# Forward pass of a five-layer graph neural network on 2048 nodes

A Trainium2 kernel in raw Bass, and a series of changes to it. Each change is traced through the code, then its result is given.

The kernel gives each engine its own block and orders the engines with hand-written semaphores. Node features pass through five layers in `NCH` = 4 chunks of `TPC` = 4 tiles of 128 rows. In layers 0, 1, 2 and 4 the sync engine's `load_x` brings a chunk into `xr`, the vector engine's `post` adds the residual and normalises it in place, and `store_x` writes it to `x_after` or `out`. Layer 3 loads nothing: `residual` copies from `pb[T1_BANK]` into `xr`, `normed` writes `hl`, and the sync engine stores `hl` to `h_parts`, from which `x_hi` and `x_lo` are loaded for layer 4. Every one of these stores adds 16 to `s_xout[q]`, four per layer, so the count stands at 64, 128, 192, 256 and 320 after layers 0 to 4, and the waits on it are set by this count.

## The inputs

The reference program's inputs, by name, type and shape:

~~~text
x: float32 [2048, 512]
src: int32 [34816]
dst: int32 [34816]
edge_attr_64: float32 [34816, 64]
edge_weight: float32 [34816]
L0_gnn_weight: float32 [512, 512]
L0_gnn_self_weight: float32 [512, 512]
L0_gnn_bn_gamma: float32 [512]
L0_gnn_bn_beta: float32 [512]
L1_gnn_W_l: float32 [512, 512]
L1_gnn_b_l: float32 [512]
L1_gnn_W_r: float32 [512, 512]
L1_gnn_gamma: float32 [512]
L1_gnn_beta: float32 [512]
L2_gnn_u: float32 [1, 16]
L2_gnn_W1: float32 [576, 1024]
L2_gnn_b1: float32 [1024]
L2_gnn_W2: float32 [1024, 512]
L2_gnn_b2: float32 [512]
L3_gnn_W1_0: float32 [512, 512]
L3_gnn_W1_1: float32 [512, 512]
L3_gnn_b1: float32 [512]
L3_gnn_gamma: float32 [512]
L3_gnn_beta: float32 [512]
L3_gnn_W2_0: float32 [512, 512]
L3_gnn_W2_1: float32 [512, 512]
L3_gnn_b2: float32 [512]
~~~

## The kernel

This version passes the check below. Parts that the changes do not touch are left out, as marked.

~~~python
from contextlib import contextmanager
import concourse.bass as bass
from concourse import mybir
FP32 = mybir.dt.float32
FP16 = mybir.dt.float16
BF16 = mybir.dt.bfloat16
I32 = mybir.dt.int32
U32 = mybir.dt.uint32
ALU = mybir.AluOpType
ACT = mybir.ActivationFunctionType
AX = mybir.AxisListType
P = 128
N, D, E = 2048, 512, 34816
HID, EDGE_IN = 1024, 64
NT = N // P
FT = D // P
HT = HID // P
CW = 512
NCH = N // CW
TPC = CW // P
EDGE_TILES = E // P
LOT = 16
LOTS = EDGE_TILES // LOT
KEYS = NT * NT
ST = 2 * TPC + 1
STEPS = NCH * NT
SLOT_TILES = STEPS * ST
GROUP = 3
GROUPS = ST // GROUP
OH_RING = 4
REC = 6
AW_RING = 4
ZERO_COLS = 2048
ZERO_DMAS = SLOT_TILES * EDGE_IN // ZERO_COLS
NORM_AFTER_LOTS = 2
EPS = 1e-5
SLOPE = 0.01
class Chain:
    def __init__(self, engine, sem):
        self.engine, self.sem, self.base, self.n = engine, sem, 0, 0
    def link(self, instruction):
        instruction.then_inc(self.sem, 1)
        self.n += 1
        self.engine.wait_ge(self.sem, self.base + self.n)
    def settle(self):
        self.engine.wait_ge(self.sem, self.base + self.n)
    @contextmanager
    def loop(self, times, per):
        start = self.base + self.n
        with self.engine.Fori(0, times) as i:
            self.base, self.n = start + i * per, 0
            yield i
            assert self.n == per, (self.n, per)
        self.base, self.n = start + times * per, 0
    def mark(self, instruction):
        instruction.then_inc(self.sem, 1)
        self.n += 1
def gnn_kernel(nc, x, src, dst, edge_attr, edge_weight, w0, self_w, bn_g, bn_b, wl, bl, wr, g1, be1,
               w1, b1, w2, b2, c1a, c1b, c1bias, ln_g, ln_b, c2a, c2b, c2bias, out, dbg=()):
    rec_table = nc.dram_tensor("rec_table", (P * SLOT_TILES, REC), BF16, kind="Internal").ap()
    attr_table = nc.dram_tensor("attr_table", (P * SLOT_TILES, EDGE_IN), FP32, kind="Internal").ap()
    x_after = [nc.dram_tensor(f"x_after_{i}", (N, D), FP32, kind="ExternalOutput" if dbg else "Internal").ap() for i in range(3)]
    h_parts = nc.dram_tensor("h_parts", (NT, P, 2, D), FP16, kind="Internal").ap()
    KB = 1024
    at = [(nc.sbuf_base + 31) // 32 * 32]
    def region(kb):
        start = at[0]
        at[0] += int(kb * KB)
        assert at[0] <= nc.sbuf_top, at[0] - nc.sbuf_top
        return start
    def sb(name, shape, dt, offset):
        return nc.alloc_sbuf_tensor_at(name, shape, dt, offset=offset)
# ... lines 73 to 75 left out
    def small(name, shape, dt):
        size = {FP32: 4, I32: 4, U32: 4, FP16: 2, BF16: 2}[dt]
        for n in shape[1:]:
            size *= n
        start = at[0]
        at[0] += (size + 31) // 32 * 32
        assert at[0] <= nc.sbuf_top, at[0] - nc.sbuf_top
        return sb(name, shape, dt, start)
# ... lines 84 to 132 left out
    at_parts = sb("at_parts", [P, 2, ST, 2, EDGE_IN], FP16, r_wa + 8 * KB + 4608)
    at_in = sb("at_in", [P, 2, ST, EDGE_IN], FP32, r_wb + 8 * KB)
    e2T = sb("e2T", [P, N], FP32, r_e2)
    diag = sb("diag", [P, NT, P], FP32, r_agg)
    w1_sb = sb("w1_sb", [P, 4, HID], FP32, r_wa)
    w1e_sb = sb("w1e_sb", [P, HID], FP32, r_wa + 16 * KB)
    w2_sb = sb("w2_sb", [P, HT, D], FP32, r_wb)
    h_ring = sb("h_ring", [P, 4, CW], FP32, r_agg)
    c1_sb = sb("c1_sb", [P, 2, 4, D], FP32, r_wa)
    lng_sb = sb("lng_sb", [P, D], FP32, r_wa + 16 * KB)
    lnb_sb = sb("lnb_sb", [P, D], FP32, r_wa + 18 * KB)
    c2_sb = sb("c2_sb", [P, 2, 4, D], FP32, r_wb)
    hl = sb("hl", [P, TPC, 2, D], FP16, r_e2)
    ident = small("ident", [P, P], FP32)
    iota = small("iota", [P, KEYS], BF16)
    ones16 = small("ones16", [P, P], FP16)
    ones32 = small("ones32", [P, P], FP32)
    cols = {n: small(n + "_c", [P, 4], FP32) for n in ("bn_g", "bn_b", "bl", "g1", "be1", "b2", "c1bias", "c2bias")}
    b1_sb = small("b1_c", [P, HT], FP32)
    bn_st = small("bn_st", [P, FT, NCH, 6], FP32)
    bn_mv = small("bn_mv", [P, FT, 2], FP32)
    bn_sc = small("bn_sc", [P, FT], FP32)
    bn_bi = small("bn_bi", [P, FT], FP32)
    ln_st = small("ln_st", [P, 6], FP32)
    ln_mv = small("ln_mv", [P, 2, 2], FP32)
    ln_v, ln_r, ln_u = (small(n, [P, 2], FP32) for n in ("ln_v", "ln_r", "ln_u"))
    bn_v, bn_u = (small(n, [P, FT], FP32) for n in ("bn_v", "bn_u"))
    deg = small("deg", [P, NT], FP32)
    dinv = small("dinv", [P, NT], FP32)
    dpos = small("dpos", [P, NT], FP32)
    deg_v, deg_u = (small(n, [P, NT], FP32) for n in ("deg_v", "deg_u"))
    pb = [nc.alloc_psum_tensor(f"bank{i}", [P, 512], FP32) for i in range(8)]
    RANK_BANK, T1_BANK, T2_BANK = 4, 6, 7
    S = {n: nc.alloc_semaphore(n) for n in (
        "ld_edges ld_w0 ld_x ld_self ld_par ld_recs ld_l1 ld_l2 ld_c1 ld_c2 hl_loaded init_rec init_attr "
        "inverse_ready root_ready iota_ready ident_ready tri_ready pads_ready mats_ready dve pool act "
        "key_oh_ready rank_mm ranked slots_ready rec_sent attr_sent0 attr_sent1 stage_ld0 stage_ld1 "
        "zc_ready ortho_full ortho_free squares_ready norm_ready s_scaled oh_ready oh_used adj_evac "
        "agg_step agg_full agg_copied dense_full dense_copied bn_ready z_ready y_ready t1_full t1_free normed t2_full "
        "t2_done split_done deg_full deg_done at_high at_split at_used at_oh_ready e2_done diag_ready diag_full diag_done "
        "h_full h_ready y_step at_in0 at_in1").split()}
    s_xin = [nc.alloc_semaphore(f"xin_{q}") for q in range(TPC)]
    s_xout = [nc.alloc_semaphore(f"xout_{q}") for q in range(TPC)]
    def tile_no(layer, ch, q=0):
        return layer * NT + ch * TPC + q
    def ccols(ch):
        return bass.ds(ch * CW, CW)
    ROOT_NORM, ROOT_NORM2, ROOT_BN, ROOT_DEG = 0, 1, (2, 20), 19
    ROOT_LN = (3, 21, 37, 53, 69)
    LOADS = {0: 0, 1: 1, 2: 2, 4: 3}
    attr_rows = attr_table.rearrange("(p s) r -> p (s r)", p=P)
    with nc.allow_non_contiguous_dma("parameters by column"), nc.Block() as block:
        @block.sync
        def _(sp):
            sp.dma_start(src_i[:], src.rearrange("(p c) -> p c", p=P)).then_inc(S["ld_edges"], 16)
            sp.dma_start(dst_i[:], dst.rearrange("(p c) -> p c", p=P)).then_inc(S["ld_edges"], 16)
            sp.dma_start(w_e[:], edge_weight.rearrange("(p c) -> p c", p=P)).then_inc(S["ld_edges"], 16)
            sp.dma_start(w0_sb[:], w0.rearrange("(i p) d -> p i d", p=P)).then_inc(S["ld_w0"], 16)
            sp.wait_ge(S["pads_ready"], 3)
            sp.dma_start(rec_table.rearrange("(p s) r -> p (s r)", p=P),
                         pad[:].rearrange("p s r -> p (s r)")).then_inc(S["init_rec"], 16)
            sp.dma_start(x0[:], x.rearrange("(t p) d -> p t d", p=P)).then_inc(S["ld_x"], 16)
            sp.dma_start(self_sb[:], self_w.rearrange("(i p) d -> p i d", p=P)).then_inc(S["ld_self"], 16)
            for name, vec in (("bn_g", bn_g), ("bn_b", bn_b), ("bl", bl), ("g1", g1), ("be1", be1),
                              ("b2", b2), ("c1bias", c1bias), ("c2bias", c2bias)):
                sp.dma_start(cols[name][:], vec.rearrange("(f p) -> p f", p=P)).then_inc(S["ld_par"], 16)
            sp.dma_start(b1_sb[:], b1.rearrange("(f p) -> p f", p=P)).then_inc(S["ld_par"], 16)
            for i in range(ZERO_DMAS):
                sp.dma_start(attr_rows[:, i * ZERO_COLS:(i + 1) * ZERO_COLS], zeros[:]).then_inc(S["init_attr"], 16)
            sp.wait_ge(S["init_attr"], 16 * ZERO_DMAS)
            sp.wait_ge(S["rec_sent"], 16 * EDGE_TILES)
            sp.dma_start(recs[:].rearrange("p s r -> p (s r)"),
                         rec_table.rearrange("(p s) r -> p (s r)", p=P)).then_inc(S["ld_recs"], 16)
            def load_x(layer, source, ch, so_far):
                for q in range(TPC):
                    sp.wait_ge(s_xout[q], 16 * (so_far * NCH) + 16 * ch)
                for q in range(TPC):
                    t = tile_no(layer, ch if layer < 4 else 0, q)
                    sp.wait_ge(S["t2_full"], t + 1)
                    sp.wait_ge(S["split_done"], t + 1)
                    sp.dma_start(xr[:, q, :], source[bass.ds((ch * TPC + q) * P, P), :]).then_inc(s_xin[q], 16)
            def store_x(layer, to, ch):
                for q in range(TPC):
                    sp.wait_ge(S["normed"], tile_no(layer, ch, q) + 1)
                    sp.dma_start(to[bass.ds((ch * TPC + q) * P, P), :], xr[:, q, :]).then_inc(s_xout[q], 16)
            def stored(so_far):
                for q in range(TPC):
                    sp.wait_ge(s_xout[q], 16 * so_far * NCH)
            sp.sem_inc(S["t2_full"], TPC)
            sp.sem_inc(S["split_done"], TPC)
            sp.sem_inc(S["at_split"], 2)
            sp.wait_ge(S["oh_ready"], STEPS * GROUPS)
            with sp.Fori(0, NCH) as ch:
                load_x(0, x, ch, 0)
                store_x(0, x_after[0], ch)
            stored(1)
            sp.dma_start(wl_sb[:], wl.rearrange("(i p) d -> p i d", p=P)).then_inc(S["ld_l1"], 16)
            sp.dma_start(wr_sb[:], wr.rearrange("(i p) d -> p i d", p=P)).then_inc(S["ld_l1"], 16)
            for u in range(2):
                sp.wait_ge(S[f"attr_sent{u}"], 16 * LOT * ((LOTS + 1 - u) // 2))
            with sp.Fori(0, STEPS // 2) as i:
                for u in range(2):
                    sp.wait_ge(S["at_split"], i * 2 + u + 1)
                    sp.dma_start(at_in[:, u, :, :].rearrange("p s r -> p (s r)"),
                                 attr_rows[:, bass.ds((i * 2 + u) * (ST * EDGE_IN), ST * EDGE_IN)]
                                 ).then_inc(S[f"at_in{u}"], 16)
            with sp.Fori(0, NCH) as ch:
                load_x(1, x_after[0], ch, 1)
                store_x(1, x_after[1], ch)
            stored(2)
            sp.dma_start(w1_sb[:], w1[0:D, :].rearrange("(i p) d -> p i d", p=P)).then_inc(S["ld_l2"], 16)
            for half in range(2):
                sp.dma_start(w1e_sb[half * EDGE_IN:(half + 1) * EDGE_IN, :], w1[D:D + EDGE_IN, :]).then_inc(S["ld_l2"], 16)
            sp.dma_start(w2_sb[:], w2.rearrange("(i p) d -> p i d", p=P)).then_inc(S["ld_l2"], 16)
            with sp.Fori(0, NCH) as ch:
                load_x(2, x_after[1], ch, 2)
                store_x(2, x_after[2], ch)
            stored(3)
            for i, w in enumerate((c1a, c1b)):
                sp.dma_start(c1_sb[:, i, :, :], w.rearrange("(i p) d -> p i d", p=P)).then_inc(S["ld_c1"], 16)
            for tile, vec in ((lng_sb, ln_g), (lnb_sb, ln_b)):
                sp.dma_start(tile[:], vec.rearrange("(a d) -> a d", a=1).to_broadcast([P, D])).then_inc(S["ld_c1"], 16)
            for i, w in enumerate((c2a, c2b)):
                sp.dma_start(c2_sb[:, i, :, :], w.rearrange("(i p) d -> p i d", p=P)).then_inc(S["ld_c2"], 16)
            with sp.Fori(0, NCH) as ch:
                for q in range(TPC):
                    sp.wait_ge(S["split_done"], tile_no(3, ch, q) + 1 + TPC)
                    sp.dma_start(h_parts[bass.ds(ch * TPC + q, 1), :, :, :].rearrange("a p b d -> (a p) b d"),
                                 hl[:, q, :, :]).then_inc(s_xout[q], 16)
            for q in range(TPC):
                sp.wait_ge(s_xout[q], 16 * 4 * NCH)
            sp.wait_ge(S["agg_full"], 2 * NCH)
            for i, tile in enumerate((x_hi, x_lo)):
                sp.dma_start(tile[:], h_parts[:, :, i, :].rearrange("t p d -> p t d")).then_inc(S["hl_loaded"], 16)
            with sp.Fori(0, NCH) as ch:
                load_x(4, x_after[2], ch, 4)
                store_x(4, out, ch)
            stored(5)
        @block.gpsimd
        def _(pool):
            chain = Chain(pool, S["pool"])
            nc.gpsimd.memset(zeros[:], 0.0).then_inc(S["pads_ready"], 1)
            nc.gpsimd.memset(pad[:], 0.0).then_inc(S["pads_ready"], 1)
            pool.wait_ge(S["pads_ready"], 2)
            nc.gpsimd.memset(pad[:, :, 0:2], -1.0).then_inc(S["pads_ready"], 1)
            nc.gpsimd.iota(iota[:], pattern=[[1, KEYS]], base=0, channel_multiplier=0,
                           allow_small_or_imprecise_dtypes=True).then_inc(S["iota_ready"], 1)
            chain.link(nc.gpsimd.memset(tri[:], 1.0))
            nc.gpsimd.affine_select(out=no_tri[:], in_=tri[:], compare_op=ALU.is_ge, fill=0.0, base=0,
                                    pattern=[[-1, P]], channel_multiplier=1).then_inc(S["tri_ready"], 1)
            pool.wait_ge(S["tri_ready"], 1)
            nc.gpsimd.affine_select(out=tri[:], in_=tri[:], compare_op=ALU.is_gt, fill=0.0, base=0,
                                    pattern=[[1, P]], channel_multiplier=-1).then_inc(S["tri_ready"], 1)
            chain.link(nc.gpsimd.memset(ident[:], 0.0))
            nc.gpsimd.affine_select(out=ident[:], in_=ident[:], compare_op=ALU.not_equal, fill=1.0, base=0,
                                    pattern=[[-1, P]], channel_multiplier=1).then_inc(S["ident_ready"], 1)
            nc.gpsimd.memset(ones16[:], 1.0).then_inc(S["ident_ready"], 1)
            nc.gpsimd.memset(ones32[:], 1.0).then_inc(S["ident_ready"], 1)
            pool.wait_ge(S["init_rec"], 16)
            for c in range(EDGE_TILES):
                if c % LOT == 0:
                    pool.wait_ge(S["slots_ready"], c // LOT + 1)
                pool.indirect_dma_start(out=rec_table, out_offset=bass.IndirectOffsetOnAxis(ap=slot[:, c:c + 1], axis=0),
                                        in_=rec[:, c, :], in_offset=None).then_inc(S["rec_sent"], 16)
            pool.wait_ge(S["init_attr"], 16 * ZERO_DMAS)
            attr_in = edge_attr.rearrange("(p c) r -> p c r", p=P)
            for lot in range(LOTS):
                u = lot % 2
                if lot >= 2:
                    pool.wait_ge(S[f"attr_sent{u}"], 16 * LOT * (lot // 2))
                pool.dma_start(stage[:, u, :, :], attr_in[:, lot * LOT:(lot + 1) * LOT, :]).then_inc(S[f"stage_ld{u}"], 16)
                pool.wait_ge(S[f"stage_ld{u}"], 16 * (lot // 2 + 1))
                for j in range(LOT):
                    c = lot * LOT + j
                    pool.indirect_dma_start(
                        out=attr_table, out_offset=bass.IndirectOffsetOnAxis(ap=slot[:, c:c + 1], axis=0),
                        in_=stage[:, u, j, :], in_offset=None).then_inc(S[f"attr_sent{u}"], 16)
            with pool.Fori(0, STEPS // 2) as i:
                for u in range(2):
                    pool.wait_ge(S["at_high"], i * 2 + u + 1)
                    nc.gpsimd.tensor_tensor(at_parts[:, u, :, 1, :], at_in[:, u, :, :], at_parts[:, u, :, 0, :],
                                            ALU.subtract).then_inc(S["at_split"], 1)
        @block.scalar
        def _(act):
            act.wait_ge(S["ident_ready"], 3)
            for m, v in ((eps_i, EPS), (mhalf_i, -0.5), (threehalf_i, 1.5)):
                nc.scalar.activation(m[:], ident[:], ACT.Copy, scale=v).then_inc(S["mats_ready"], 1)
            done = [0]
            def evac(to, scale=1.0, shape=None):
                n = done[0]
                bank = pb[n % 4][:] if shape is None else pb[n % 4][:].rearrange("p (a b) -> p a b", a=shape)
                act.wait_ge(S["ortho_full"], n + 1)
                done[0] += 1
                nc.scalar.activation(to, bank, ACT.Copy, scale=scale).then_inc(S["ortho_free"], 1)
            def evac_x0(t):
                evac(featT[:, :, t * P:(t + 1) * P], shape=FT)
            for i in range(4):
                evac(zcT[:, :, i * P:(i + 1) * P], shape=4)
            for i in range(4):
                evac(s_n[:, i, :])
                act.wait_ge(S["ortho_free"], done[0])
                nc.scalar.activation(sq_junk[:], s_n[:, i, :], ACT.Square, accum_out=sq_sum[:, i:i + 1]
                                     ).then_inc(S["squares_ready"], 1)
                act.wait_ge(S["squares_ready"], i + 1)
            done[0] += 1
            def root(no, to, inverse):
                act.wait_ge(S["inverse_ready"], no + 1)
                nc.scalar.activation(to, inverse, ACT.Sqrt).then_inc(S["root_ready"], 1)
# ... lines 341 to 360 left out
            for i in range(4):
                evac(t_sb[:, i, :], scale=s_rrn[:])
            act.sem_inc(S["adj_evac"], 2)
            act.sem_inc(S["agg_step"], AW_RING)
            act.sem_inc(S["dense_copied"], 4)
            act.sem_inc(S["y_step"], 4)
            act.sem_inc(S["h_ready"], 2)
            with act.Fori(0, NCH) as ch:
                for t in range(NT):
# ... lines 370 to 379 left out
            def features_to_ybuf(layer, ch, func, ready):
                act.wait_ge(S["t1_full"], tile_no(layer, ch) + TPC)
                for f in range(FT):
                    last = nc.scalar.activation(ybuf[:, f, :], featT[:, f, ccols(ch)], func,
                                                scale=bn_sc[:, f:f + 1], bias=bn_bi[:, f:f + 1])
                last.then_inc(S[ready], 1)
            def transposed_back(layer, ch):
                for q in range(TPC + 1):
                    if q < TPC:
                        root(ch * TPC + ROOT_LN[layer] + q, ln_r[:, q % 2:q % 2 + 1], ln_u[:, q % 2:q % 2 + 1])
                    if q == 0 or layer == 4:
                        continue
                    q -= 1
                    act.wait_ge(S["t2_full"], tile_no(layer, ch, q) + 1 + TPC)
                    nc.scalar.activation(featT[:, :, bass.ds((ch * TPC + q) * P, P)],
                                         pb[T2_BANK][:].rearrange("p (a b) -> p a b", a=FT),
                                         ACT.Copy).then_inc(S["t2_done"], 1)
            act.sem_inc(S["t1_full"], TPC)
            act.sem_inc(S["t2_done"], 1)
            root(ROOT_BN[0], bn_sc[:], bn_u[:])
            act.wait_ge(S["bn_ready"], 1)
# ... lines 401 to 403 left out
            root(ROOT_DEG, dinv[:], deg_u[:])
            act.sem_inc(S["at_used"], 2)
            with act.Fori(0, NCH) as ch:
                for t in range(NT):
# ... lines 408 to 431 left out
            for layer, bias in ((3, "c1bias"), (4, "c2bias")):
                with act.Fori(0, NCH) as ch:
# ... lines 434 to 438 left out
                    act.wait_ge(S["dense_copied"], (layer - 1) * NCH * FT + ch * FT + FT + 4)
                    act.sem_inc(S["y_ready"], 1)
                    transposed_back(layer, ch)
        @block.vector
        def _(dve):
            chain = Chain(dve, S["dve"])
            V = nc.vector
            def invert(no, v, u):
                chain.link(V.reciprocal(u, v))
                dve.sem_inc(S["inverse_ready"], 1)
            def inverse_root(no, v, u, r):
                dve.wait_ge(S["root_ready"], no + 1)
                chain.link(V.tensor_tensor(u, r, r, ALU.mult))
                chain.link(V.tensor_tensor(u, u, v, ALU.mult))
                chain.link(V.tensor_scalar(u, u, -0.5, 1.5, ALU.mult, ALU.add))
                chain.link(V.tensor_tensor(r, r, u, ALU.mult))
# ... lines 455 to 487 left out
            dve.wait_ge(S["iota_ready"], 1)
            dve.sem_inc(S["ranked"], 2)
            top2 = top[:].rearrange("p (c two) -> p c two", two=2)
            rank2 = rank[:].rearrange("p (c two) -> p c two", two=2)
            def rank_lots(first, count):
                with chain.loop(count, 7) as i:
                    c0 = i * LOT + first * LOT
                    def extract(j):
                        dve.wait_ge(S["rank_mm"], c0 + j + 1)
                        V.tensor_tensor_reduce(out=ranked_junk[:, j % 2, :], in0=pb[RANK_BANK + j % 2][:, 0:KEYS],
                                               in1=key_oh[:, j % OH_RING, :], scale=1.0, scalar=0.0,
                                               op0=ALU.mult, op1=ALU.add, accum_out=rank[:, j:j + 1]
                                               ).then_inc(S["ranked"], 1)
                    for j in range(LOT):
                        V.tensor_scalar(key_oh[:, j % OH_RING, :], iota[:], key[:, bass.ds(c0 + j, 1)], None,
                                        ALU.is_equal).then_inc(S["key_oh_ready"], 1)
                        if j >= 1:
                            extract(j - 1)
                    extract(LOT - 1)
                    dve.wait_ge(S["ranked"], c0 + LOT + 2)
                    lot = bass.ds(c0, LOT)
                    chain.link(V.tensor_tensor(rank2[:, :, 1], top2[:, bass.ds(i * (LOT // 2) + first * (LOT // 2), LOT // 2), 1],
                                               rank2[:, :, 1], ALU.subtract))
                    chain.mark(V.tensor_scalar(past1[:], rank[:], float(P), float(1 - P * SLOT_TILES), ALU.is_ge, ALU.mult))
                    chain.mark(V.scalar_tensor_tensor(past2[:], rank[:], float(2 * P), third[:, lot], ALU.is_ge, ALU.mult))
                    chain.link(V.scalar_tensor_tensor(row[:], rank[:], float(SLOT_TILES), base[:, lot], ALU.mult, ALU.add))
                    chain.link(V.tensor_tensor(row[:], row[:], past1[:], ALU.add))
                    chain.link(V.tensor_tensor(row[:], row[:], past2[:], ALU.add))
                    chain.link(V.tensor_scalar(slot[:, lot], row[:], 0.0, float(P * SLOT_TILES - 1), ALU.max, ALU.min))
                    dve.sem_inc(S["slots_ready"], 1)
            rank_lots(0, NORM_AFTER_LOTS)
            dve.wait_ge(S["ortho_full"], 9)
            chain.link(V.tensor_reduce(s_tot[:], pb[0][:, 0:4], AX.X, ALU.add))
            dve.sem_inc(S["ortho_free"], 1)
            invert(ROOT_NORM, s_tot[:], s_u[:])
            inverse_root(ROOT_NORM, s_tot[:], s_u[:], s_rn[:])
            chain.link(V.tensor_tensor(s_tot[:], s_tot[:], s_rn[:], ALU.mult))
            dve.sem_inc(S["inverse_ready"], 1)
            inverse_root(ROOT_NORM2, s_tot[:], s_u[:], s_rrn[:])
            dve.sem_inc(S["norm_ready"], 1)
            rank_lots(NORM_AFTER_LOTS, LOTS - NORM_AFTER_LOTS)
            dve.wait_ge(S["ld_recs"], 16)
            chain.link(V.tensor_copy(dst_keep[:], recs[:, :, 1]))
            dve.sem_inc(S["oh_used"], OH_RING)
            with dve.Fori(0, NCH) as ch:
                for g in range(NT * GROUPS):
                    dve.wait_ge(S["oh_used"], ch * (NT * GROUPS) + g + 1)
                    for i in range(GROUP):
                        s = bass.ds(ch * (NT * ST) + g * GROUP + i, 1)
                        V.tensor_scalar(oh[:, g % OH_RING, i, 0, :], iota[:, 0:P], recs[:, s, 0], None, ALU.is_equal)
                        V.tensor_scalar(oh[:, g % OH_RING, i, 1, :], iota[:, 0:P], recs[:, s, 1], None, ALU.is_equal)
                        for k in range(3):
                            last = V.tensor_scalar(oh[:, g % OH_RING, i, 2 + k, :], iota[:, 0:P], recs[:, s, 1],
                                                   recs[:, s, 2 + k], ALU.is_equal, ALU.mult)
                    last.then_inc(S["oh_ready"], 1)
            def batch_norm(no, gamma, beta, copied):
                dve.wait_ge(S["dense_copied"], copied)
                for f in range(FT):
                    for ch in range(NCH):
                        chain.mark(V.bn_stats(bn_st[:, f, ch, :], featT[:, f, ch * CW:(ch + 1) * CW]))
                chain.settle()
                for f in range(FT):
                    chain.link(V.bn_aggr(bn_mv[:, f, :], bn_st[:, f, :, :]))
                chain.link(V.tensor_scalar(bn_v[:], bn_mv[:, :, 1], EPS, None, ALU.add))
                invert(no, bn_v[:], bn_u[:])
                inverse_root(no, bn_v[:], bn_u[:], bn_sc[:])
                chain.link(V.tensor_tensor(bn_sc[:], bn_sc[:], cols[gamma][:], ALU.mult))
                chain.link(V.scalar_tensor_tensor(bn_bi[:], bn_mv[:, :, 0], -1.0, bn_sc[:], ALU.mult, ALU.mult))
                chain.link(V.tensor_tensor(bn_bi[:], bn_bi[:], cols[beta][:], ALU.add))
                dve.sem_inc(S["bn_ready"], 1)
            def post(layer, ch):
                def residual(q):
                    t = tile_no(layer, ch, q)
                    x_q, z, u = xr[:, q, :], pb[T1_BANK][:], q % 2
                    dve.wait_ge(S["t1_full"], t + 1 + TPC)
                    if layer == 3:
                        dve.wait_ge(S["t2_full"], t + 1)
                        dve.wait_ge(s_xout[q], 16 * 3 * NCH)
                        chain.link(V.tensor_copy(x_q, z))
                    else:
                        dve.wait_ge(s_xin[q], 16 * (LOADS[layer] * NCH + 1) + ch * 16)
                        if layer in (1, 2):
                            chain.link(V.scalar_tensor_tensor(x_q, x_q, 2.0, z, ALU.mult, ALU.add))
                        else:
                            chain.link(V.tensor_tensor(x_q, x_q, z, ALU.add))
                    chain.link(V.bn_stats(ln_st[:], x_q))
                    dve.sem_inc(S["t1_free"], 1)
                    chain.link(V.bn_aggr(ln_mv[:, u, :], ln_st[:]))
                    chain.link(V.tensor_scalar(ln_v[:, u:u + 1], ln_mv[:, u, 1:2], EPS, None, ALU.add))
                    invert(None, ln_v[:, u:u + 1], ln_u[:, u:u + 1])
                def normed(q):
                    nt = bass.ds(ch * TPC + q, 1)
                    x_q, u = xr[:, q, :], q % 2
                    inverse_root(ch * TPC + ROOT_LN[layer] + q, ln_v[:, u:u + 1], ln_u[:, u:u + 1], ln_r[:, u:u + 1])
                    chain.link(V.tensor_scalar(x_q, x_q, ln_mv[:, u, 0:1], ln_r[:, u:u + 1], ALU.subtract, ALU.mult))
                    if layer == 3:
                        chain.link(V.tensor_tensor(x_q, x_q, lng_sb[:], ALU.mult))
                        chain.link(V.tensor_tensor(x_q, x_q, lnb_sb[:], ALU.add))
                        chain.link(V.scalar_tensor_tensor(x_q, x_q, SLOPE, x_q, ALU.mult, ALU.max))
                    dve.sem_inc(S["normed"], 1)
                    if layer in (0, 2):
                        hi, lo = (part[:, nt, :].rearrange("p a d -> p (a d)") for part in (x_hi, x_lo))
                    elif layer == 3:
                        hi, lo = hl[:, q, 0, :], hl[:, q, 1, :]
                        dve.wait_ge(s_xout[q], 16 * 3 * NCH + ch * 16)
                    if layer == 0:
                        chain.link(V.tensor_copy(hi, x_q))
                        chain.link(V.tensor_tensor(lo, x_q, hi, ALU.subtract))
                    elif layer in (2, 3):
                        chain.link(V.tensor_scalar(hi, x_q, dinv[:, nt], None, ALU.mult))
                        chain.link(V.scalar_tensor_tensor(lo, x_q, dinv[:, nt], hi, ALU.mult, ALU.subtract))
                    dve.sem_inc(S["split_done"], 1)
                if layer == 1:
                    dve.wait_ge(S["z_ready"], ch + 1)
                    for f in range(FT):
                        last = V.scalar_tensor_tensor(ybuf[:, f, :], ybuf[:, f, :], SLOPE, ybuf[:, f, :], ALU.mult, ALU.max)
                    last.then_inc(S["y_ready"], 1)
                for q in range(TPC):
                    residual(q)
                    if q >= 1:
                        normed(q - 1)
                normed(TPC - 1)
            dve.sem_inc(S["t1_free"], 1)
            dve.wait_ge(S["ld_par"], 16 * 9)
            batch_norm(ROOT_BN[0], "bn_g", "bn_b", 4 + NCH * FT)
            with chain.loop(NCH, 12 * TPC) as ch:
                post(0, ch)
            for ch in range(NCH):
                dve.wait_ge(S["deg_full"], ch + 1)
                chain.link(V.tensor_scalar(colscale[:, ch * CW:(ch + 1) * CW], pb[ch][:], 1.0, None, ALU.max))
                dve.sem_inc(S["deg_done"], 1)
                chain.link(V.reciprocal(colscale[:, ch * CW:(ch + 1) * CW], colscale[:, ch * CW:(ch + 1) * CW]))
            for t in range(NT):
                chain.link(V.tensor_reduce(deg[:, t:t + 1], adj[:, t, :], AX.X, ALU.add))
            chain.mark(V.tensor_scalar(dpos[:], deg[:], 0.0, None, ALU.is_gt))
            chain.link(V.tensor_scalar(deg_v[:], deg[:], 1.0, None, ALU.max))
            invert(ROOT_DEG, deg_v[:], deg_u[:])
            inverse_root(ROOT_DEG, deg_v[:], deg_u[:], dinv[:])
            chain.link(V.tensor_tensor(dinv[:], dinv[:], dpos[:], ALU.mult))
            def aggregated(agg_no, dense_no, ch):
                dve.wait_ge(S["agg_full"], ch + agg_no + 1)
                dve.wait_ge(S["dense_full"], ch * FT + dense_no)
                for f in range(FT):
                    V.tensor_tensor(aggT[:, f, :], pb[f][:], colscale[:, ccols(ch)], ALU.mult).then_inc(S["agg_copied"], 1)
            with dve.Fori(0, NCH) as ch:
                aggregated(0, NCH * FT, ch)
                for t in range(NT):
                    dve.wait_ge(S["at_used"], ch * NT + t + 1)
                    for i in range(ST):
                        last = V.tensor_scalar(at_oh[:, t % 2, i, :], iota[:, 0:P],
                                               dst_keep[:, bass.ds(ch * (NT * ST) + t * ST + i, 1)], None, ALU.is_equal)
                    last.then_inc(S["at_oh_ready"], 1)
                dve.wait_ge(S["at_used"], ch * NT + NT + 2)
                V.tensor_tensor(e2T[:, ccols(ch)], pb[4][:], colscale[:, ccols(ch)], ALU.mult).then_inc(S["e2_done"], 1)
            dve.wait_ge(S["dense_full"], 2 * NCH * FT)
            dve.wait_ge(S["e2_done"], NCH)
            for t in range(NT):
                V.tensor_scalar(diag[:, t, :], ident[:], dinv[:, t:t + 1], -1.0, ALU.mult, ALU.mult
                                ).then_inc(S["diag_ready"], 1)
            batch_norm(ROOT_BN[1], "g1", "be1", 4 + 2 * NCH * FT)
            dve.wait_ge(S["diag_full"], 1)
            for ch in range(NCH):
                V.tensor_copy(colscale[:, ch * CW:(ch + 1) * CW], pb[ch][:]).then_inc(S["diag_done"], 1)
            with chain.loop(NCH, 10 * TPC) as ch:
                post(1, ch)
            with chain.loop(NCH, 12 * TPC) as ch:
                post(2, ch)
            dve.wait_ge(S["diag_done"], NCH)
            dve.wait_ge(S["ld_c1"], 16 * 4)
            with chain.loop(NCH, 15 * TPC) as ch:
                aggregated(NCH, 2 * NCH * FT, ch)
                post(3, ch)
            with chain.loop(NCH, 10 * TPC) as ch:
                aggregated(2 * NCH, 3 * NCH * FT, ch)
                post(4, ch)
        @block.tensor
        def _(pe):
            mm, tp = nc.tensor.matmul, nc.tensor.transpose
            pieces, ranks = [0], [0]
            PIECES = 4 + 4 + 1 + 4 + 4 * (12 + 4) + 4
            def ranks_up_to(limit):
                while ranks[0] < min(limit, EDGE_TILES):
                    c = ranks[0]
                    ranks[0] += 1
                    bank = pb[RANK_BANK + c % 2][:, 0:KEYS]
                    pe.wait_ge(S["key_oh_ready"], c + 1)
                    pe.wait_ge(S["ranked"], c + 1)
                    mm(bank, no_tri[:], key_oh[:, (c + 2) % OH_RING, :], start=(c < 2), stop=True, skip_group_check=True)
                    mm(bank, tri[:], key_oh[:, c % OH_RING, :], start=False, stop=True,
                       skip_group_check=True).then_inc(S["rank_mm"], 1)
            def piece(products, needs=0):
                n = pieces[0]
                pieces[0] += 1
                if max(n - 3, needs) > 0:
                    pe.wait_ge(S["ortho_free"], max(n - 3, needs))
                products(pb[n % 4]).then_inc(S["ortho_full"], 1)
                lots = EDGE_TILES * (n + 1) // (PIECES - 4)
                ranks_up_to(min(lots, NORM_AFTER_LOTS * LOT) if n <= 8 else lots)
            def transposes(blocks):
                def go(bank):
                    for k, b in enumerate(blocks):
                        last = tp(bank[:, k * P:(k + 1) * P], b, ident[:])
                    return last
                return go
            def product(lhs, rhs, i, extra=None):
                def go(bank):
                    if extra is not None:
                        mm(bank[:], extra[0][:], extra[1][:, i, :], start=True, stop=False)
                    for k in range(4):
                        last = mm(bank[:], lhs[:, k, i * P:(i + 1) * P], rhs[:, k, :],
                                  start=(k == 0 and extra is None), stop=(k == 3))
                    return last
                return go
            def x0_transposes(t):
                piece(transposes([x0[:, t, f * P:(f + 1) * P] for f in range(FT)]))
# ... lines 703 to 708 left out
            def gram(i):
                def go(bank):
                    product(zcT, zcT, i)(bank)
                    return mm(bank[:, i * P:(i + 1) * P], eps_i[:], ident[:], start=False, stop=True, skip_group_check=True)
                return go
# ... lines 714 to 720 left out
            def first_b(i):
                def go(bank):
                    mm(bank[:], mhalf_i[:], s_n[:, i, :], start=True, stop=True)
                    return mm(bank[:, i * P:(i + 1) * P], threehalf_i[:], ident[:], start=False, stop=True, skip_group_check=True)
                return go
# ... lines 726 to 750 left out
            def aggregate_x0(ch, t):
                pe.wait_ge(S["adj_evac"], ch * NT + t + 1 + 2)
                for f in range(FT):
                    last = mm(pb[f][:], x0[:, t, f * P:(f + 1) * P], aw[:, t % AW_RING, :], start=(t == 0), stop=(t == NT - 1))
                last.then_inc(S["agg_step"], 1)
            def dense(bank, pairs, f):
                n = 0
                for w, feat in pairs:
                    for k in range(FT):
                        last = mm(bank[:], w[:, k, f * P:(f + 1) * P], feat(k), start=(n == 0), stop=(n == 2 * FT - 1))
                        n += 1
                last.then_inc(S["dense_full"], 1)
# ... lines 763 to 794 left out
                def there(q):
                    pe.wait_ge(S["t1_free"], tile_no(layer, ch, q) + 1)
                    for f in range(FT):
                        last = tp(pb[T1_BANK][:, f * P:(f + 1) * P], ybuf[:, f, q * P:(q + 1) * P], ident[:])
                    last.then_inc(S["t1_full"], 1)
                def back(q):
                    pe.wait_ge(S["normed"], tile_no(layer, ch, q) + 1)
                    pe.wait_ge(S["t2_done"], tile_no(layer, ch, q) + 1)
                    for f in range(FT):
                        last = tp(pb[T2_BANK][:, f * P:(f + 1) * P], xr[:, q, f * P:(f + 1) * P], ident[:])
                    last.then_inc(S["t2_full"], 1)
# ... lines 806 to 814 left out
            def aggregate(ch, copied):
                pe.wait_ge(S["agg_copied"], ch * FT + copied)
                for t in range(NT):
                    for f in range(FT):
                        mm(pb[f][:], x_hi[:, t, f * P:(f + 1) * P], adj[:, t, ccols(ch)], start=(t == 0), stop=False)
                        last = mm(pb[f][:], x_lo[:, t, f * P:(f + 1) * P], adj[:, t, ccols(ch)], start=False, stop=(t == NT - 1))
                last.then_inc(S["agg_full"], 1)
# ... lines 822 to 855 left out
                def hidden_to_out(i):
                    pe.wait_ge(S["h_ready"], ch * HT + i + 1 + 2)
                    for f in range(FT):
                        last = mm(pb[f][:], w2_sb[:, i, f * P:(f + 1) * P], h_ring[:, i % 4, :], start=(i == 0), stop=(i == HT - 1))
                    last.then_inc(S["y_step"], 1)
# ... lines 861 to 887 left out
_INS = ['x', 'src', 'dst', 'edge_attr_64', 'edge_weight', 'L0_gnn_weight', 'L0_gnn_self_weight', 'L0_gnn_bn_gamma',
# ... lines 889 to 891 left out
def kernel(**inputs):
# ... lines 893 to 898 left out
    for name in _INS:
        a = _np.ascontiguousarray(inputs[name])
        arrays[f"in_{name}"] = a
        args.append(nc.dram_tensor(f"in_{name}", a.shape, _mybir.dt.from_np(a.dtype), kind="ExternalInput").ap())
    out = nc.dram_tensor("out_0", (N, D), FP32, kind="ExternalOutput").ap()
# ... lines 904 to 907 left out
~~~

## The check

Each version is built for the chip and then run in the instruction-level simulator with its race detector on. The run must end, and the outputs must be finite and agree with the reference within bounds. A version can fail by a data race (a PSUM bank conflict among them), a semaphore race, a deadlock, NaN or inf, wrong values, a read of memory that it has not written, or a refusal by the build. The simulator fills memory that was never written with NaN and refuses most reads of bytes that still belong to an earlier tile.

## Change 1, to the kernel above

~~~diff
--- before.py
+++ after.py
@@ -205,7 +205,7 @@
                          rec_table.rearrange("(p s) r -> p (s r)", p=P)).then_inc(S["ld_recs"], 16)
             def load_x(layer, source, ch, so_far):
                 for q in range(TPC):
-                    sp.wait_ge(s_xout[q], 16 * (so_far * NCH) + 16 * ch)
+                    sp.wait_ge(s_xout[q], 16 * (so_far * NCH + 1) + 16 * ch)
                 for q in range(TPC):
                     t = tile_no(layer, ch if layer < 4 else 0, q)
                     sp.wait_ge(S["t2_full"], t + 1)
@@ -217,10 +217,12 @@
                     sp.dma_start(to[bass.ds((ch * TPC + q) * P, P), :], xr[:, q, :]).then_inc(s_xout[q], 16)
             def stored(so_far):
                 for q in range(TPC):
-                    sp.wait_ge(s_xout[q], 16 * so_far * NCH)
+                    sp.wait_ge(s_xout[q], 16 * (so_far * NCH + 1))
             sp.sem_inc(S["t2_full"], TPC)
             sp.sem_inc(S["split_done"], TPC)
             sp.sem_inc(S["at_split"], 2)
+            for q in range(TPC):
+                sp.sem_inc(s_xout[q], 16)
             sp.wait_ge(S["oh_ready"], STEPS * GROUPS)
             with sp.Fori(0, NCH) as ch:
                 load_x(0, x, ch, 0)
@@ -260,7 +262,7 @@
                     sp.dma_start(h_parts[bass.ds(ch * TPC + q, 1), :, :, :].rearrange("a p b d -> (a p) b d"),
                                  hl[:, q, :, :]).then_inc(s_xout[q], 16)
             for q in range(TPC):
-                sp.wait_ge(s_xout[q], 16 * 4 * NCH)
+                sp.wait_ge(s_xout[q], 16 * (4 * NCH + 1))
             sp.wait_ge(S["agg_full"], 2 * NCH)
             for i, tile in enumerate((x_hi, x_lo)):
                 sp.dma_start(tile[:], h_parts[:, :, i, :].rearrange("t p d -> p t d")).then_inc(S["hl_loaded"], 16)
@@ -589,7 +591,7 @@
                         hi, lo = (part[:, nt, :].rearrange("p a d -> p (a d)") for part in (x_hi, x_lo))
                     elif layer == 3:
                         hi, lo = hl[:, q, 0, :], hl[:, q, 1, :]
-                        dve.wait_ge(s_xout[q], 16 * 3 * NCH + ch * 16)
+                        dve.wait_ge(s_xout[q], 16 * (3 * NCH + 1) + ch * 16)
                     if layer == 0:
                         chain.link(V.tensor_copy(hi, x_q))
                         chain.link(V.tensor_tensor(lo, x_q, hi, ALU.subtract))
~~~

The change adds 16 to each `s_xout[q]` before the first `load_x` and raises the waits on it by 16, except the layer 3 wait in `residual`. Two things are to be checked: whether each raised wait names a count that the stores issued before it reach, and whether the layer 3 copy into `x_q` follows the last layer 2 store from `xr`.

Each `s_xout[q]` starts at 16 and gains 64 per layer: 80, 144 and 208 after layers 0, 1 and 2, 272 after the `h_parts` stores, 336 after layer 4. `stored(1)`, `stored(2)`, `stored(3)` and `stored(5)` ask for exactly 80, 144, 208 and 336, and the wait ahead of the `hl_loaded` loads asks for 272. `load_x` asks for 16 at layer 0, chunk 0, which the increment alone gives, and for one store more with each chunk. The wait in `normed` asks for 208 + 16 * `ch`, which needs `ch` stores of `hl`. Every raised wait is reachable and counts every store issued before it.

In `residual`, `16 * 3 * NCH` is 192: the initial 16 and eleven stores, one short of layer 2's last. The sync engine, however, issues the four `ld_c1` loads only after `stored(3)` has seen 208. The vector engine passes `dve.wait_ge(S["ld_c1"], 16 * 4)` before layer 3's loop, and 64 needs all four loads. The copy into `x_q` therefore follows the twelfth store from `xr`.

Verdict: it passes the check.

Result: the version passed the check.

## Change 2, on top of change 1

~~~diff
--- before.py
+++ after.py
@@ -262,7 +262,7 @@
                     sp.dma_start(h_parts[bass.ds(ch * TPC + q, 1), :, :, :].rearrange("a p b d -> (a p) b d"),
                                  hl[:, q, :, :]).then_inc(s_xout[q], 16)
             for q in range(TPC):
-                sp.wait_ge(s_xout[q], 16 * (4 * NCH + 1))
+                sp.wait_ge(s_xout[q], 16 * 4 * NCH)
             sp.wait_ge(S["agg_full"], 2 * NCH)
             for i, tile in enumerate((x_hi, x_lo)):
                 sp.dma_start(tile[:], h_parts[:, :, i, :].rearrange("t p d -> p t d")).then_inc(S["hl_loaded"], 16)
@@ -564,7 +564,7 @@
                     dve.wait_ge(S["t1_full"], t + 1 + TPC)
                     if layer == 3:
                         dve.wait_ge(S["t2_full"], t + 1)
-                        dve.wait_ge(s_xout[q], 16 * 3 * NCH)
+                        dve.wait_ge(s_xout[q], 16 * (3 * NCH + 1))
                         chain.link(V.tensor_copy(x_q, z))
                     else:
                         dve.wait_ge(s_xin[q], 16 * (LOADS[layer] * NCH + 1) + ch * 16)
~~~

The change lowers the sync engine's `s_xout[q]` wait ahead of the `hl_loaded` loads by 16 and raises the layer 3 wait in `residual` by 16. Two things are to be checked: whether the layer 3 copy into `x_q` waits for a count that the earlier stores reach, and whether all stores to `h_parts` have landed before `x_hi` and `x_lo` are loaded from it.

`s_xout[q]` holds 16 before any store, and the twelve stores of layers 0 to 2 add 192, which makes 208. The wait in `residual` now asks for `16 * (3 * NCH + 1)`, also 208. No `h_parts` store is needed for it, and it includes layer 2's last store. The copy into `x_q` is therefore neither blocked nor early.

The `h_parts` loop issues one store per chunk for each `q`, writing row block `ch * TPC + q` and taking `s_xout[q]` to 224, 240, 256 and 272. The wait after the loop asks for `16 * 4 * NCH`, which is 256. Chunk 2's store satisfies it, while chunk 3's stores, blocks 12 to 15, may still be writing. The next wait, `sp.wait_ge(S["agg_full"], 2 * NCH)`, counts matmul groups of the tensor engine and says nothing about these DMAs.

The loads read `h_parts[:, :, i, :]`, all 16 blocks. Sharing the sync engine's queue does not make a DMA's read wait for an earlier DMA's write; a wait on the completion count does. For `q` = 0 the load of `x_hi` can read block 12 before its store has landed.

Verdict: it fails with a data race.

Result: the version failed with a data race.

~~~text
RaceCondition: Single-core race (core 0)
READ(h_parts) without proper synchronization with prior op WRITE(h_parts) that updates xout_0 to 272, but this READ only waited on xout_0 >= 256. Both are SDMA packets (numbered per (queue, engine) ring, over the whole run, in the order their producers registered them): prior is packets on HWDGE queue of SP (qSPDynamicHW) engines 0,1,2,3,4,5,6,7,8,9,10,11,12,13,14,15 (#219 on engine 0); current is packets on HWDGE queue of SP (qSPDynamicHW) engines 0,1,2,3,4,5,6,7,8,9,10,11,12,13,14,15 (#223 on engine 0): same ring (engine 0), but no packet from #219 up to (not including) #223 carries DMB, and [cut]
[cut]
~~~

## Change 3, on top of change 1

~~~diff
--- before.py
+++ after.py
@@ -205,7 +205,7 @@
                          rec_table.rearrange("(p s) r -> p (s r)", p=P)).then_inc(S["ld_recs"], 16)
             def load_x(layer, source, ch, so_far):
                 for q in range(TPC):
-                    sp.wait_ge(s_xout[q], 16 * (so_far * NCH + 1) + 16 * ch)
+                    sp.wait_ge(s_xout[q], 16 * (so_far * NCH) + 16 * ch)
                 for q in range(TPC):
                     t = tile_no(layer, ch if layer < 4 else 0, q)
                     sp.wait_ge(S["t2_full"], t + 1)
@@ -564,7 +564,7 @@
                     dve.wait_ge(S["t1_full"], t + 1 + TPC)
                     if layer == 3:
                         dve.wait_ge(S["t2_full"], t + 1)
-                        dve.wait_ge(s_xout[q], 16 * 3 * NCH)
+                        dve.wait_ge(s_xout[q], 16 * (3 * NCH + 1))
                         chain.link(V.tensor_copy(x_q, z))
                     else:
                         dve.wait_ge(s_xin[q], 16 * (LOADS[layer] * NCH + 1) + ch * 16)
~~~

The change lowers the `s_xout[q]` wait in `load_x` by 16 and raises the layer 3 wait on it in `residual` by 16. Two things are to be checked: whether each load into `xr[:, q, :]` starts only after the previous chunk's store has finished reading it, and whether the raised wait in `residual` names a count reached without any layer 3 store.

`load_x` asks for `16 * (so_far * NCH) + 16 * ch`, and 16 is there from the start, so at `ch` = 1 of layer 0 no store need have landed. The load can be issued with the previous store in flight. Both DMAs move 128 rows of 512 values of `xr[:, q, :]` from the sync engine, so one SDMA engine serves a given partition in both. The Trainium skill, "DMA: Bandwidth & Descriptors", states that such descriptors start in order and that an earlier one has finished reading when a later one completes. The store's read of `xr` stays ahead of the load. What the store writes is not read by that layer's loads, and `stored` at 80, 144 and 208 closes each layer before the next reads it.

In `residual` the wait is now 16 * 13 = 208: the initial 16 and twelve stores of layers 0 to 2. The first `h_parts` store would make it 224. That store waits for `split_done`, added after `residual`, but 208 needs none of them, so no circle forms.

Verdict: it passes the check.

Result: the version passed the check.

## Change 4, on top of change 1

~~~diff
--- before.py
+++ after.py
@@ -564,7 +564,7 @@
                     dve.wait_ge(S["t1_full"], t + 1 + TPC)
                     if layer == 3:
                         dve.wait_ge(S["t2_full"], t + 1)
-                        dve.wait_ge(s_xout[q], 16 * 3 * NCH)
+                        dve.wait_ge(s_xout[q], 16 * (3 * NCH + 1))
                         chain.link(V.tensor_copy(x_q, z))
                     else:
                         dve.wait_ge(s_xin[q], 16 * (LOADS[layer] * NCH + 1) + ch * 16)
~~~

The change raises the layer 3 wait on `s_xout[q]` in `residual` by 16, from `16 * 3 * NCH` to `16 * (3 * NCH + 1)`. Two things are to be checked: whether the initial increment and the stores of layers 0 to 2 reach that count before any `h_parts` store is needed, and whether the copy into `x_q` follows the last layer 2 store from `xr`.

The sync engine adds 16 to every `s_xout[q]` before its first `load_x`. Layers 0, 1 and 2 each run `store_x` for four chunks, adding 64 per layer, so the count is 16 + 192 = 208 when layer 2 has been stored. The raised wait asks for 16 * 13 = 208. The `h_parts` stores of layer 3 wait for `split_done`, which the vector engine adds at the end of `normed`, after `residual` has passed. A wait here in chunk 0 that needed one of them would close a circle; 208 needs none, and in chunks 1 to 3 the same constant is already exceeded or met, since the count only grows.

The twelfth store for each `q` is layer 2's chunk 3, which reads `xr[:, q, :]` and lifts the count from 192 to 208. `V.tensor_copy(x_q, z)` follows the wait on that count, so the store has finished before the copy overwrites its source. The same holds a second time through `stored(3)`, also 208, which precedes the `ld_c1` loads that the vector engine awaits before the layer 3 loop.

Verdict: it passes the check.

Result: the version passed the check.

## Change 5, on top of change 3

~~~diff
--- before.py
+++ after.py
@@ -564,7 +564,7 @@
                     dve.wait_ge(S["t1_full"], t + 1 + TPC)
                     if layer == 3:
                         dve.wait_ge(S["t2_full"], t + 1)
-                        dve.wait_ge(s_xout[q], 16 * (3 * NCH + 1))
+                        dve.wait_ge(s_xout[q], 16 * 3 * NCH)
                         chain.link(V.tensor_copy(x_q, z))
                     else:
                         dve.wait_ge(s_xin[q], 16 * (LOADS[layer] * NCH + 1) + ch * 16)
~~~

The change lowers the layer 3 wait on `s_xout[q]` in `residual` by 16 and leaves the wait in `load_x` as it stands. Two things are to be checked: whether `stored(3)` and `ld_c1` order the layer 3 copy into `x_q` after the last layer 2 store, and whether each `load_x` into `xr[:, q, :]` follows the end of the previous chunk's store.

Layer 2's last store takes `s_xout[q]` from 192 to 208, while `residual` now asks for `16 * 3 * NCH` = 192, which does not include that store. `stored(3)` asks for `16 * (3 * NCH + 1)` = 208 for every `q`, and only then does the sync engine issue the four `ld_c1` loads. The vector engine needs 64 on `ld_c1`, four full loads, before its layer 3 loop. The copy into `x_q` thus follows the last layer 2 store from `xr`.

In `load_x`, the initial 16 stands in for one store, so a load at chunk `ch` may be issued before the store of chunk `ch - 1` has ended. The store reads `xr[:, q, :]` and the load writes it, with the same 128 rows, on the same queue and split over the same SDMA engines. The Trainium skill, "DMA: Bandwidth & Descriptors", gives this pair its order: when the later descriptor completes, the earlier has finished reading, and only its writing may be open. That writing goes to `x_after` or `out`, which the same layer's loads never read. The data in `xr` stays whole.

Verdict: it passes the check.

Result: the version passed the check.
